# A change to a kernel

A Trainium2 kernel in Tile for eight cores. Each change is traced through the code before it is run; then its result is given, and at the end why.

## The kernel

This version passes the check below.

~~~python
import concourse.bass as bass
from concourse import mybir
from concourse.libnrt import PhysicalAddress
from concourse.kernels.custom_comms.operand import DstId, remote_transfer
from concourse.kernels.custom_comms.subchip_allgather import NODE, plan
BF = mybir.dt.bfloat16
F32 = mybir.dt.float32
A = mybir.AluOpType
F = mybir.ActivationFunctionType
BIG = 30000.0
NH = 16
NC = 8
def input_shard_spec():
    b = ("core_a", "core_b")
    return {
        "L0_attn_hidden_states": (b, None, None),
        "L0_c": (b, None),
        "L0_attn_W_z": (None, "hbm"),
        "L0_attn_W_b": (None, "hbm"),
        "L0_attn_W_a": (None, "hbm"),
        "L0_attn_W_out": ("hbm", None),
        "L0_attn_dt_bias": ("hbm",),
        "L0_attn_A_log": ("hbm",),
    }
def kernel(tc, ins, outs):
    nc = tc.nc
    V, S, G, T, D = nc.vector, nc.scalar, nc.gpsimd, nc.tensor, nc.sync
    half = nc.sync.partition_id() % 2
    x_d, c_d = ins["L0_attn_hidden_states"], ins["L0_c"]
    wqkv, cw, cb = ins["L0_attn_W_qkv"], ins["L0_attn_conv_w"], ins["L0_attn_conv_b"]
    part_d = nc.dram_tensor("part_d", [1024, 256], BF)
    import contextlib
    with contextlib.ExitStack() as es:
        pool = lambda name, bufs=1, **k: es.enter_context(tc.tile_pool(name=name, bufs=bufs, **k))
        cp = pool("const")
        dr = pool("dr", 1, space=bass.MemoryType.DRAM)
        drp = pool("drp", 2, space=bass.MemoryType.DRAM)
        ps = pool("ps", 2, space=bass.MemoryType.PSUM)
        PSN = {"x": 3, "b": 2, "y": 2}
        def psum(tag, dt=F32, cols=512):
            return ps.tile([128, cols], dt, name=tag, tag=tag, bufs=PSN[tag])
        nwp = pool("nw")
        I32 = mybir.dt.int32
        def rsqrt(out, x, n, tag="f"):
            t = nwp.tile([128, 32], I32, name="nw_t" + tag, bufs=1)
            u = nwp.tile([128, 32], F32, name="nw_u" + tag, bufs=1)
            V.tensor_scalar(t[:, 0:n], x.bitcast(I32), 1, None, A.logical_shift_right)
            V.tensor_scalar(t[:, 0:n], t[:, 0:n], -1.0, 1597463007.0, A.mult, A.add)
            y = t[:, 0:n].bitcast(F32)
            for it in range(3):
                V.tensor_tensor(u[:, 0:n], y, y, A.mult)
                V.scalar_tensor_tensor(u[:, 0:n], u[:, 0:n], -0.5, x, A.mult, A.mult)
                V.scalar_tensor_tensor(out if it == 2 else y, u[:, 0:n], 1.5, y, A.add, A.mult)
        def weave(*items):
            live = [[g, float(n), 0, bg] for g, n, bg in [(i + (False,))[:3] for i in items]]
            while any(not l[3] for l in live):
                l = min(live, key=lambda l: (l[2] + 1) / l[1])
                try:
                    next(l[0])
                    l[2] += 1
                except StopIteration:
                    live.remove(l)
        def chain(*gens):
            for g in gens:
                yield from g
        ident = cp.tile([128, 128], BF, name="ident")
        ident_f = cp.tile([128, 128], F32, name="ident_f")
        ones_b = cp.tile([128, 128], BF, name="ones_b")
        mask_big = cp.tile([128, 128], BF, name="mask_big")
        cbv = cp.tile([128, 128], BF, name="cbv")
        onehot = lambda c: ident[:, c:c + 1].to_broadcast([128, 128])
        TT = [cp.tile([128, NH, 128], BF, name=f"TT{i}") for i in range(2)]
        WS = [cp.tile([128, NH, 128], BF, name="W0")] * 2
        mask16 = cp.tile([128, 4, 16], BF, name="mask16")
        Y0 = [cp.tile([128, 8, 4, 32], BF, name=f"Y0_{i}") for i in range(2)]
        Yd = [cp.tile([128, 576], BF, name=f"Yd_{i}") for i in range(2)]
        Y2d = cp.tile([128, 576], BF, name="Y2d")
        rnP = cp.tile([128, 128], F32, name="rnP")
        rstP = cp.tile([128, 128], F32, name="rstP")
        ssb = ps.tile([128, 512], F32, name="ssb", tag="ss", bufs=1)
        d2s = [dr.tile([2, 64, 32, 32], BF, name=f"d2_{i}") for i in range(2)]
        e_d = [dr.tile([128, NH, 128], BF, name=f"e_d{n}") for n in range(NC)]
        cT = cp.tile([128, 2], BF, name="cT")
        wqk = cp.tile([128, 2, 2048], BF, name="wqk")
        wv = cp.tile([128, 2, 2048], BF, name="wv")
        wz = cp.tile([128, 2, 2048], BF, name="wz")
        wout = cp.tile([128, NH, 256], BF, name="wout")
        cwf = cp.tile([128, 32, 4], F32, name="cwf")
        cbqf = cp.tile([128, 16], F32, name="cbqf")
        hT = cp.tile([128, 2, 1027], BF, name="hT")
        modc = cp.tile([128, 4, 2], F32, name="modc")
        gbB = cp.tile([128, 256], BF, name="gbB")
        gaB = cp.tile([128, 256], F32, name="gaB")
        tails = cp.tile([128, 32, 3], BF, name="tails")
        diag = cp.tile([128, 64, 128], BF, name="diag")
        diagv = cp.tile([128, 64, 128], BF, name="diagv")
        gamC = cp.tile([128, 128], F32, name="gamC")
        dj = cp.tile([128, 128], BF, name="dj")
        neG = cp.tile([128, 128], F32, name="neG")
        rows_d = dr.tile([128, 4, 2, 128], BF, name="rows_d")
        expg_d = dr.tile([128, 128], BF, name="expg_d")
        es2 = es
        stg = es2.enter_context(tc.tile_pool(name="stg", bufs=2))
        QK, VT, AT, PT, RQ, D2, OG, OB = {}, {}, {}, {}, {}, {}, {}, {}
        def proj_raw(w, t, t0, s):
            cp_ = V.tensor_copy if s == 0 and w is wv else S.copy
            dst = stg.tile([128, 2, 259], BF, name="raw", bufs=4)
            pr = psum("y")
            for j in range(2):
                for k in range(2):
                    T.matmul(pr[:, 256 * j:256 * j + 256], lhsT=w[:, k, (t + j) * 128:(t + j) * 128 + 128],
                             rhs=hT[:, k, 3 + s * 256:3 + s * 256 + 256], start=(k == 0), stop=(k == 1))
            tl = tails[:, t0 + t:t0 + t + 2, :]
            cp_(dst[:, :, 0:3], tl)
            cp_(dst[:, :, 3:259], pr[:].rearrange("p (a b) -> p a b", a=2))
            if s < 3:
                cp_(tl, pr[:].rearrange("p (a b) -> p a b", a=2)[:, :, 253:256])
            return dst
        def proj_qk(s, gt=None):
            qk = stg.tile([128, 16, 256], BF, name="qk", bufs=3)
            QK[s] = qk
            raws = {}
            pcs = {}
            pnS = stg.tile([128, 2, 16], F32, name="pnS", bufs=1)
            def raw(t):
                raws[t] = proj_raw(wqk, t, 0, s)
                if s == 0:
                    for i in range(8):
                        V.tensor_scalar(diag[:, 4 * t + i, :], ident[:], cwf[:, t + i // 4, i % 4:i % 4 + 1], None, A.mult)
            def conv(t):
                pc = pcs[t] = psum("b" if s == 0 else "y")
                for j in range(2):
                    for i in range(4):
                        T.matmul(pc[:, 256 * j:256 * j + 256], lhsT=diag[:, 4 * (t + j) + i, :], rhs=raws[t][:, j, 3 - i:259 - i], start=(i == 0), stop=(i == 3))
            def act(t):
                for j in range(2):
                    S.activation(qk[:, t + j, :], pcs[t][:, 256 * j:256 * j + 256], F.Silu, bias=cbqf[:, t + j:t + j + 1])
            def norm(t):
                sq = stg.tile([128, 2, 256], BF, name="sqk", bufs=1)
                V.tensor_tensor(sq[:], qk[:, t:t + 2, :], qk[:, t:t + 2, :], A.mult)
                pn = psum("y")
                for cc in range(2):
                    for j in range(2):
                        c0 = cc * 2 + j
                        T.matmul(pn[:, c0:c0 + 1], lhsT=sq[:, j, cc * 128:cc * 128 + 128], rhs=ones_b[:, 0:1], start=True, stop=True)
                V.tensor_copy(pnS[:, :, t:t + 2], pn[:, 0:4].rearrange("p (a b) -> p a b", a=2))
            if s == 0:
                ops = dict(r=raw, c=conv, a=act, n=norm, g=lambda t: next(gt))
                for o in "r0 r2 r4 g g r6 c0 a0 c2 g r8 a2 c4 n0 r10 a4 c6 n2 g r12 a6 c8 n4 r14 a8 c10 n6 a10 c12 n8 a12 c14 n10 a14 n12 n14 g".split():
                    ops[o[0]](int(o[1:] or 0))
                    yield
            else:
                for t in range(0, 24, 2):
                    if t < 16:
                        raw(t)
                        yield
                    if 6 <= t <= 20:
                        conv(t - 6)
                        act(t - 6)
                        yield
                    if t >= 8:
                        norm(t - 8)
                yield
            rn0 = stg.tile([128, 2, 16], F32, name="rn0", bufs=1)
            rn1 = stg.tile([128, 2, 16], F32, name="rn1", bufs=1)
            rq = stg.tile([128, 2, 2, 8], F32, name="rq", bufs=3)
            RQ[s] = rq
            pn = pnS
            V.tensor_scalar(rn0[:, :, 0:8], pn[:, :, 0:8], 128.0, 128e-6, A.mult, A.add)
            V.tensor_scalar(rn0[:, :, 8:16], pn[:, :, 8:16], 1e-6, None, A.add)
            rsqrt(rn1[:].rearrange("p a b -> p (a b)"), rn0[:].rearrange("p a b -> p (a b)"), 32, "q")
            V.tensor_copy(rq[:, 0, :, :], rn1[:, :, 0:8])
            V.tensor_tensor(rq[:, 1, :, :], rn1[:, :, 0:8], rn1[:, :, 0:8], A.mult)
            V.tensor_copy(rnP[:, 0:16].rearrange("p (a b) -> p a b", a=2), rn1[:, :, 8:16])
            yield
            prt = psum("y")[:, 0:128]
            T.transpose(prt, rnP[:], ident_f[:])
            rT = stg.tile([128, 128], BF, name="rT", bufs=1)
            V.tensor_copy(rT[:], prt)
            yield
            for cc in range(2):
                for t in range(0, 8, 4):
                    pb = psum("y")
                    for j in range(4):
                        T.matmul(pb[:, j * 128:j * 128 + 128], lhsT=onehot(cc * 8 + t + j), rhs=rT[:], start=True, stop=True)
                    kk = qk[:, 8 + t:12 + t, cc * 128:cc * 128 + 128]
                    V.tensor_tensor(kk, kk, pb[:].rearrange("p (a b) -> p a b", a=4), A.mult)
                    yield
        with tc.tile_pool(name="setup", bufs=1) as sp:
            cbq = sp.tile([128, 16], BF, name="cbq")
            ones_f = sp.tile([128, 128], F32, name="ones_f")
            upper_f = sp.tile([128, 128], F32, name="upper_f")
            upper = sp.tile([128, 128], BF, name="upper")
            mask_t = sp.tile([128, 64], F32, name="mask_t")
            mask_u = sp.tile([128, 64], F32, name="mask_u")
            wab = sp.tile([128, 2, 32], BF, name="wab")
            cwq = sp.tile([128, 32, 4], BF, name="cwq")
            gam = sp.tile([128, 1], BF, name="gam")
            gamf = sp.tile([128, 1], F32, name="gamf")
            dtb = sp.tile([128, NH], BF, name="dtb")
            alb = sp.tile([128, NH], BF, name="alb")
            wmod = sp.tile([128, 2, 1536], BF, name="wmod")
            xt = sp.tile([128, 8, 256], BF, name="xt")
            seta = stg.tile([128, 16, 256], BF, name="qk", bufs=3)[:].rearrange("p a (b c) -> p (a b) c", b=2)
            SETS = [(seta[:, 0:16, :], seta[:, 16:32, :]),
                    tuple(stg.tile([128, NH, 128], BF, name="pP", bufs=4)[:] for _ in range(2))]
            zt = stg.tile([128, NH, 128], BF, name="at", bufs=2)
            G.memset(zt[:], 0.0)
            z_d = dr.tile([128, NH, 128], BF, name="z_d")
            D.dma_start(out=cT[:], in_=c_d[0:1, :].rearrange("o (k p) -> p (o k)", p=128))
            S.dma_start(out=xt[:], in_=x_d[0, :, :].rearrange("(t p) d -> p t d", p=128))
            D.dma_start(out=wmod[:], in_=ins["L0_wmod"][:, :].rearrange("(k p) n -> p k n", p=128))
            for j in range(2):
                D.dma_start(out=wqk[:, :, 1024 * j:1024 * j + 1024],
                            in_=wqkv[:, bass.ds(half * 1024 + 2048 * j, 1024)].rearrange("(k p) n -> p k n", p=128))
                D.dma_start(out=cwq[:, 8 * j:8 * j + 8, :],
                            in_=cw[bass.ds(half * 1024 + 2048 * j, 1024), :].rearrange("(t p) k -> p t k", p=128))
                D.dma_start(out=cbq[:, 8 * j:8 * j + 8],
                            in_=cb[bass.ds(half * 1024 + 2048 * j, 1024)].rearrange("(t p) -> p t", p=128))
            S.dma_start(out=wab[:, :, 0:16], in_=ins["L0_attn_W_a"][:, :].rearrange("(k p) n -> p k n", p=128))
            S.dma_start(out=wab[:, :, 16:32], in_=ins["L0_attn_W_b"][:, :].rearrange("(k p) n -> p k n", p=128))
            S.dma_start(out=dtb[:], in_=ins["L0_attn_dt_bias"][:].unsqueeze(0).to_broadcast([128, NH]))
            S.dma_start(out=alb[:], in_=ins["L0_attn_A_log"][:].unsqueeze(0).to_broadcast([128, NH]))
            S.dma_start(out=gam[:], in_=ins["L0_attn_norm_gamma"][:].unsqueeze(1))
            D.dma_start(out=cwq[:, 16:32, :], in_=cw[bass.ds(half * 2048 + 4096, 2048), :].rearrange("(t p) k -> p t k", p=128))
            D.dma_start(out=wv[:], in_=wqkv[:, bass.ds(half * 2048 + 4096, 2048)].rearrange("(k p) n -> p k n", p=128))
            D.dma_start(out=wout[:], in_=ins["L0_attn_W_out"][:, :].rearrange("(h p) n -> p h n", p=128))
            D.dma_start(out=z_d[:, :, :], in_=zt[:])
            D.dma_start(out=wz[:], in_=ins["L0_attn_W_z"][:, :].rearrange("(k p) n -> p k n", p=128))
            G.memset(ones_f[:], 1.0)
            G.affine_select(out=ident_f[:], in_=ones_f[:], pattern=[[-1, 128]], compare_op=A.is_equal, fill=0.0, base=0, channel_multiplier=1)
            G.affine_select(out=upper_f[:], in_=ones_f[:], pattern=[[1, 128]], compare_op=A.is_ge, fill=0.0, base=0, channel_multiplier=-1)
            G.affine_select(out=mask_t[:], in_=ones_f[:, 0:64], pattern=[[-32, 4], [0, 16]], compare_op=A.is_ge, fill=0.0, base=-16, channel_multiplier=1)
            G.affine_select(out=mask_u[:], in_=mask_t[:], pattern=[[32, 4], [0, 16]], compare_op=A.is_ge, fill=0.0, base=31, channel_multiplier=-1)
            G.tensor_copy(mask16[:].rearrange("p a b -> p (a b)"), mask_u[:])
            for t in (tails, rnP, rstP, *Y0, *Yd, Y2d):
                G.memset(t[:], 0.0)
            V.tensor_copy(ident[:], ident_f[:])
            V.tensor_copy(upper[:], upper_f[:])
            V.memset(ones_b[:], 1.0)
            V.memset(hT[:, :, 0:3], 0.0)
            V.memset(cbv[:], 0.0)
            D.dma_start(out=cbv[0:16, :], in_=cb[bass.ds(half * 2048 + 4096, 2048)].rearrange("(h c) -> h c", c=128))
            V.tensor_scalar(mask_big[:], upper[:], BIG, -BIG, A.mult, A.add)
            sc = sp.tile([128, 2], BF, name="sc")
            S.activation(sc[:], cT[:], F.Silu)
            eA = sp.tile([128, NH], F32, name="eA")
            S.activation(eA[:], alb[:], F.Exp)
            scb = sp.tile([128, 2, 128], BF, name="scb")
            V.tensor_copy(scb[:], sc[:].unsqueeze(2).to_broadcast([128, 2, 128]))
            st = sp.tile([128, 8, 6], F32, name="st")
            mv = sp.tile([128, 8, 2], F32, name="mv")
            rs = sp.tile([128, 8], F32, name="rs")
            rs0 = sp.tile([128, 8], F32, name="rs0")
            for t in range(8):
                V.bn_stats(st[:, t, :], xt[:, t, :])
                V.bn_aggr(mv[:, t, :], st[:, t, :])
            V.tensor_scalar(rs0[:], mv[:, :, 1], 1e-5, None, A.add)
            rsqrt(rs[:], rs0[:], 8)
            pm = psum("x")
            for m, blk in enumerate((0, 1, 3, 4)):
                for k2 in range(2):
                    col = m * 2 + k2
                    for k in range(2):
                        T.matmul(pm[:, col:col + 1], lhsT=wmod[:, k, blk * 256 + k2 * 128: blk * 256 + k2 * 128 + 128], rhs=sc[:, k:k + 1],
                                 start=(k == 0), stop=(k == 1))
            V.tensor_copy(modc[:].rearrange("p a b -> p (a b)"), pm[:, 0:8])
            V.tensor_scalar(modc[:, 1, :], modc[:, 1, :], 1.0, None, A.add)
            V.tensor_scalar(modc[:, 3, :], modc[:, 3, :], 1.0, None, A.add)
            xn = sp.tile([128, 8, 256], BF, name="xn")
            for g in range(2):
                for t in range(4 * g, 4 * g + 4):
                    V.tensor_scalar(xn[:, t, :], xt[:, t, :], mv[:, t, 0:1], rs[:, t:t + 1], A.subtract, A.mult)
                for k in range(2):
                    pt = psum("x", BF, 1024)
                    for t in range(4):
                        T.transpose(pt[:, t * 128:t * 128 + 128], xn[:, 4 * g + t, k * 128:k * 128 + 128], ident[:])
                    S.activation(hT[:, k, 3 + g * 512:3 + g * 512 + 512], pt[:, 0:512], F.Identity,
                                 scale=modc[:, 1, k:k + 1], bias=modc[:, 0, k:k + 1])
            V.tensor_copy(cbqf[:], cbq[:])
            V.tensor_copy(cwf[:, 0:16, :], cwq[:, 0:16, :])
            G.tensor_copy(cwf[:, 16:32, :], cwq[:, 16:32, :])
            def gates():
                pab = psum("x")
                for t in range(8):
                    for k in range(2):
                        T.matmul(pab[:, t * 32:t * 32 + 32], lhsT=hT[:, k, 3 + t * 128:3 + t * 128 + 128], rhs=wab[:, k, :],
                                 start=(k == 0), stop=(k == 1))
                ab = sp.tile([128, 8, 32], F32, name="ab")
                V.tensor_tensor(ab[:, :, 0:16], pab[:, 0:256].rearrange("p (c n) -> p c n", c=8)[:, :, 0:16],
                                dtb[:].unsqueeze(1).to_broadcast([128, 8, 16]), A.add)
                V.tensor_scalar(ab[:, :, 16:32], pab[:, 0:256].rearrange("p (c n) -> p c n", c=8)[:, :, 16:32], -1.0, None, A.mult)
                yield
                ax = sp.tile([128, 8, 32], F32, name="ax")
                V.scalar_tensor_tensor(ax[:].rearrange("p a b -> p (a b)"), ab[:].rearrange("p a b -> p (a b)"), -1.0, ab[:].rearrange("p a b -> p (a b)"), A.mult, A.min)
                S.activation(ax[:], ax[:], F.Exp)
                S.activation(ax[:], ax[:], F.Ln, bias=1.0)
                V.scalar_tensor_tensor(ab[:].rearrange("p a b -> p (a b)"), ab[:].rearrange("p a b -> p (a b)"), 0.0,
                                       ax[:].rearrange("p a b -> p (a b)"), A.max, A.add)
                gg = sp.tile([128, 8, NH], F32, name="gg")
                V.tensor_tensor(gg[:], ab[:, :, 0:16], eA[:].unsqueeze(1).to_broadcast([128, 8, NH]), A.mult)
                V.tensor_scalar(gg[:], gg[:], -1.0, -28.0, A.mult, A.max)
                yield
                gg2 = gg[:].rearrange("p a b -> p (a b)")
                pG = psum("x")
                T.matmul(pG[:, 0:128], lhsT=upper_f[:], rhs=gg2, start=True, stop=True)
                T.matmul(pG[:, 128:256], lhsT=ones_f[:], rhs=gg2, start=True, stop=True)
                Gt = sp.tile([128, 128], F32, name="Gt")
                Ct = sp.tile([128, 128], F32, name="Ct")
                lb = sp.tile([128, 8, NH], F32, name="lb")
                V.tensor_scalar(lb[:], ab[:, :, 16:32], -1.0, None, A.mult)
                V.tensor_copy(Gt[:], pG[:, 0:128])
                V.tensor_tensor(Ct[:], lb[:].rearrange("p a b -> p (a b)"), Gt[:], A.subtract)
                djf = sp.tile([128, 2, 128], F32, name="djf")
                V.tensor_copy(djf[:, 0, :], pG[:, 128:256])
                V.tensor_tensor(djf[:, 1, :], djf[:, 0, :], Ct[:], A.add)
                pT = psum("x")
                T.transpose(pT[:, 0:128], Gt[:], ident_f[:])
                T.transpose(pT[:, 128:256], Ct[:], ident_f[:])
                gT = sp.tile([128, 128], F32, name="gT")
                V.tensor_copy(gT[:], pT[:, 0:128])
                rows = sp.tile([128, 4, 2, 128], BF, name="rows")
                V.memset(rows[:].rearrange("p a b c -> p (a b c)"), 1.0)
                for q in range(2):
                    V.tensor_copy(rows[:, 2 * q, 1 - q, :], pT[:, q * 128:q * 128 + 128])
                    V.tensor_tensor(rows[:, 2 * q + 1, 1 - q, :], pT[:, q * 128:q * 128 + 128], rows[:, 2 * q, 1 - q, :], A.subtract)
                D.dma_start(out=rows_d[:, :, :, :], in_=rows[:])
                yield
                pg = psum("x")
                for m, blk in enumerate((2, 5)):
                    for k in range(2):
                        T.matmul(pg[:, m * 256:m * 256 + 256], lhsT=scb[:, k, :], rhs=wmod[:, k, blk * 256:blk * 256 + 256],
                                 start=(k == 0), stop=(k == 1))
                g0 = sp.tile([128, 512], F32, name="g0")
                g1 = sp.tile([128, 512], F32, name="g1")
                V.tensor_copy(g0[:], pg[:])
                V.tensor_scalar(g1[:], g0[:], 0.0, 2.0, A.is_ge, A.mult)
                V.scalar_tensor_tensor(g0[:], g0[:], -1.0, g0[:], A.mult, A.max)
                V.tensor_scalar(g0[:], g0[:], 0.25, None, A.max)
                V.scalar_tensor_tensor(g1[:], g1[:], -1.0, g0[:], A.add, A.mult)
                V.tensor_copy(gbB[:], g1[:, 256:512])
                V.tensor_copy(gamf[:], gam[:])
                V.tensor_copy(gaB[:], g1[:, 0:256])
                V.tensor_scalar(gamf[:], gamf[:], 0.5, None, A.mult)
                V.tensor_scalar(wout[:], wout[:], gamf[:], None, A.mult)
                for t in range(16):
                    G.tensor_tensor(diagv[:, 4 * t:4 * t + 4, :], ident[:].unsqueeze(1).to_broadcast([128, 4, 128]),
                                    cwf[:, 16 + t, :].unsqueeze(2).to_broadcast([128, 4, 128]), A.mult)
                yield
                S.activation(gamC[:], djf[:, 0, :], F.Exp)
                S.activation(dj[:], djf[:, 1, :], F.Exp)
                S.activation(neG[:], Gt[:], F.Exp)
                V.tensor_scalar(neG[:], neG[:], -1.0, None, A.mult)
                expg = sp.tile([128, 128], BF, name="expg")
                S.activation(expg[:], gT[:], F.Exp)
                D.dma_start(out=expg_d[:, :], in_=expg[:])
                yield
            with tc.manual_schedule(engines={mybir.EngineType.Activation, mybir.EngineType.PE}):
                weave((proj_qk(0, gates()), 60))
        w1 = es2.enter_context(tc.tile_pool(name="w1", bufs=2))
        So = w1.tile([128, NH, 128], BF, name="Sst", bufs=1)
        EE = {}
        def load_rows(ns):
            for n in ns:
                b = 32 * (n % 4)
                for w in range(2):
                    (D if n < 2 else G).dma_start(out=SETS[n // 4][w][b:b + 4, :, :], in_=rows_d[n * NH:n * NH + NH, :, w, :].rearrange("h r t -> r h t"))
        def decay(ns):
            for n in ns:
                el, er = SETS[n // 4]
                b = slice(32 * (n % 4), 32 * (n % 4) + 4)
                if n < 2:
                    et = EE[n] = w1.tile([128, NH, 128], BF, name="ee", bufs=2)
                else:
                    et = stg.tile([128, NH, 128], BF, name="vt", bufs=4)
                for g in range(4):
                    pe = psum("x")
                    p4 = pe[:].rearrange("p (a b) -> p a b", a=4)
                    mb = mask_big[:].unsqueeze(1).to_broadcast([128, 4, 128])
                    on_pe = n >= 2 and g % 2 == 0
                    if on_pe:
                        T.matmul(p4, lhsT=ident[:], rhs=mb, start=True, stop=False)
                    for j in range(4):
                        T.matmul(pe[:, j * 128:j * 128 + 128], lhsT=el[b, 4 * g + j, :], rhs=er[b, 4 * g + j, :], start=not on_pe, stop=(j == 3 or not on_pe))
                    if not on_pe:
                        V.tensor_tensor(p4, p4, mb, A.add)
                    S.activation(et[:, 4 * g:4 * g + 4, :].rearrange("p a b -> p (a b)"), pe[:], F.Exp)
                    yield
                if n >= 2:
                    G.dma_start(out=e_d[n][:, :, :], in_=et[:])
        def proj_v(s):
            rv = {}
            def conv(q, cc):
                if s not in VT:
                    VT[s] = [stg.tile([128, NH, 128], BF, name="vt", bufs=4) for _ in range(2)]
                vt = VT[s]
                pv = psum("y")
                for j in range(4):
                    r = rv[2 * q + j // 2]
                    T.matmul(pv[:, j * 128:j * 128 + 128], lhsT=onehot(4 * q + j), rhs=cbv[:], start=True, stop=False)
                    for i in range(4):
                        c0 = 3 + cc * 128 - i
                        T.matmul(pv[:, j * 128:j * 128 + 128], lhsT=r[:, j % 2, c0:c0 + 128], rhs=diagv[:, 16 * q + 4 * j + i, :],
                                 start=False, stop=(i == 3))
                S.activation(vt[cc][:, 4 * q:4 * q + 4, :].rearrange("p a b -> p (a b)"), pv[:], F.Silu)
            for q in range(5):
                for u in range(2):
                    if q < 4:
                        rv[2 * q + u] = proj_raw(wv, 4 * q + 2 * u, 16, s)
                        yield
                    if q > 0:
                        conv(q - 1, u)
                        yield
        def prep(n):
            s, cc = n // 2, n % 2
            if n >= 2:
                EE[n] = w1.tile([128, NH, 128], BF, name="ee", bufs=2)
                D.dma_start(out=EE[n][:], in_=e_d[n][:, :, :])
            tk = slice(cc * 128, cc * 128 + 128)
            qk = QK[s]
            at = stg.tile([128, NH, 128], BF, name="at", bufs=2)
            pP = stg.tile([128, NH, 128], BF, name="pP", bufs=4)
            AT[n], PT[n] = at, pP
            ee = EE[n]
            for g in range(4):
                pk = psum("b")
                for w in range(2):
                    for j in range(2):
                        kh = 2 * g + j
                        T.matmul(pk[:, (2 * w + j) * 128:(2 * w + j) * 128 + 128], lhsT=qk[:, 8 + kh, tk], rhs=qk[:, 8 * (1 - w) + kh, tk], start=True, stop=True)
                kks = w1.tile([128, 2, 2, 128], BF, name="kks", bufs=2)
                S.copy(kks[:].rearrange("p a b c -> p (a b c)"), pk[:])
                e4 = ee[:, 4 * g:4 * g + 4, :].rearrange("p (a b) c -> p a b c", b=2)
                for w, dst in ((0, at), (1, pP)):
                    V.tensor_tensor(dst[:, 4 * g:4 * g + 4, :].rearrange("p (a b) c -> p a b c", b=2),
                                    kks[:, w, :, :].unsqueeze(2).to_broadcast([128, 2, 2, 128]), e4, A.mult)
                yield
        def inv(n):
            E = V if n == 0 else G
            d1 = drp.tile([64, 32, 32], BF, name="d1")
            for r in range(4):
                D.dma_start(out=d1[16 * r:16 * r + 16, :, :].rearrange("h j i -> j h i"), in_=AT[n][32 * r:32 * r + 32, :, 32 * r:32 * r + 32])
            a16 = w1.tile([128, 16, 16], BF, name="a16", bufs=2)
            t16 = w1.tile([128, 16, 16], F32, name="t16", bufs=2)
            tmp = w1.tile([128, 16, 16], BF, name="tmp16", bufs=2)
            o16 = w1.tile([128, 2, 16, 16], BF, name="o16", bufs=2)
            for u in range(2):
                us = slice(16 * u, 16 * u + 16)
                D.dma_start(out=a16[64 * u:64 * u + 64, :, :], in_=d1[:, us, us])
            E.memset(t16[:], 0.0)
            E.memset(t16[:].rearrange("p a b -> p (a b)")[:, ::17], 1.0)
            yield
            for j in range(15):
                m = 15 - j
                E.tensor_tensor(tmp[:, :m, :j + 1], a16[:, j, j + 1:].unsqueeze(2).to_broadcast([128, m, j + 1]),
                                t16[:, j:j + 1, :j + 1].to_broadcast([128, m, j + 1]), A.mult)
                E.tensor_tensor(t16[:, j + 1:, :j + 1], t16[:, j + 1:, :j + 1], tmp[:, :m, :j + 1], A.subtract)
                yield
            for w in range(2):
                E.tensor_copy(o16[:, w, :, :], t16[:] if w == 0 else t16[:].rearrange("p a b -> p b a"))
                for u in range(2):
                    us = slice(16 * u, 16 * u + 16)
                    D.dma_start(out=d2s[n % 2][w, :, us, us], in_=o16[64 * u:64 * u + 64, w, :, :])
            yield
        def merge(n):
            tt, at, W, d2 = TT[n % 2], AT[n], WS[n % 2], d2s[n % 2]
            b = [slice(32 * r, 32 * r + 32) for r in range(4)]
            G.memset(W[b[1], :, 0:32], 0.0)
            for w, dst in ((0, W), (1, tt)):
                for r in range(4):
                    D.dma_start(out=dst[b[r], :, b[r]], in_=d2[w, 16 * r:16 * r + 16, :, :].rearrange("h i c -> i h c"))
            yield
            MM = lambda out, lhsT, rhs: T.matmul(out, lhsT=lhsT, rhs=rhs, start=True, stop=True)
            for step in range(6):
                for g8 in range(2):
                    half_step(step, g8, tt, at, W, MM)
                    yield
        def half_step(step, g8, tt, at, W, MM):
            b = [slice(32 * r, 32 * r + 32) for r in range(4)]
            hs = slice(g8 * 8, g8 * 8 + 8)
            hd = range(8 * g8, 8 * g8 + 8)
            y0, yd, y2 = Y0[g8], Yd[g8], Y2d
            m4 = lambda v: v.rearrange("p (m c) -> p m c", m=4)
            m2 = lambda v: v.rearrange("p (a c) -> p a c", a=2)
            ydv = yd[:, 0:512].rearrange("p (h c) -> p h c", h=8)
            y2v = y2[:, 0:512].rearrange("p (h c) -> p h c", h=8)
            if step == 0:
                p0 = psum("b")
                for i, h in enumerate(hd):
                    MM(m4(p0[:, i * 64:i * 64 + 64]), at[:, h, :], m4(W[:, h, :])[:, :, 0:16])
                V.tensor_tensor(y0[:, :, :, 0:16], p0[:].rearrange("p (h m c) -> p h m c", h=8, m=4),
                                mask16[:].unsqueeze(1).to_broadcast([128, 8, 4, 16]), A.mult)
            elif step == 1:
                pb = psum("b")
                for i, h in enumerate(hd):
                    MM(m4(pb[:, i * 64:i * 64 + 64]), tt[:, h, :], y0[:, i, :, 0:16])
                pa = psum("b")
                for i, h in enumerate(hd):
                    MM(m4(pa[:, i * 64:i * 64 + 64]), y0[:, i, :, :].rearrange("p m c -> p (m c)"), m4(tt[:, h, :])[:, :, 16:32])
                va = pa[:].rearrange("p (h m c) -> p h m c", h=8, m=4)
                vb = pb[:].rearrange("p (h m c) -> p h m c", h=8, m=4)
                for r in range(3):
                    wsl = W[b[r], hs, 32 * r:32 * r + 16]
                    V.tensor_tensor(wsl, wsl, vb[b[r], :, r, :], A.subtract)
                for r in range(4):
                    S.mul(tt[32 * r:32 * r + 16, hs, 32 * r + 16:32 * r + 32], va[32 * r:32 * r + 16, :, r, :], -1.0)
            elif step == 2:
                p1 = psum("b")
                v1 = p1[:].rearrange("p (h c) -> p h c", h=8)
                for i, h in enumerate(hd):
                    MM(m2(v1[:, i, :]), at[:, h, :], m2(W[:, h, :])[:, :, 0:32])
                V.tensor_copy(ydv[b[1], :, 0:32], v1[b[1], :, 0:32])
                V.tensor_copy(ydv[b[3], :, 32:64], v1[b[3], :, 32:64])
            elif step == 3:
                p3 = psum("b")
                v3 = p3[:, 0:256].rearrange("p (h c) -> p h c", h=8)
                for i, h in enumerate(hd):
                    MM(v3[:, i, :], tt[:, h, :], ydv[:, i, 0:32])
                p2 = psum("b")
                v2 = p2[:].rearrange("p (h c) -> p h c", h=8)
                for i, h in enumerate(hd):
                    MM(m2(v2[:, i, :]), yd[:, 64 * i:64 * i + 128], m2(tt[:, h, :])[:, :, 32:64])
                S.mul(W[b[1], hs, 0:32], v3[b[1], :, :], -1.0)
                S.mul(tt[b[0], hs, 32:64], v2[b[0], :, 0:32], -1.0)
                S.mul(tt[b[2], hs, 96:128], v2[b[1], :, 32:64], -1.0)
            elif step == 4:
                p4 = psum("b")
                v4 = p4[:].rearrange("p (h c) -> p h c", h=8)
                for i, h in enumerate(hd):
                    MM(v4[:, i, :], at[:, h, :], W[:, h, 0:64])
                S.copy(y2v[64:128, :, :], v4[64:128, :, :])
            else:
                p5 = psum("b")
                v5 = p5[:].rearrange("p (h c) -> p h c", h=8)
                for i, h in enumerate(hd):
                    MM(v5[:, i, :], y2[:, 64 * i:64 * i + 128], tt[:, h, 64:128])
                S.mul(tt[0:64, hs, 64:128], v5[0:64, :, :], -1.0)
        def seq(n):
            s, cc = n // 2, n % 2
            tk = slice(cc * 128, cc * 128 + 128)
            tt, qk, vt, pP = TT[cc], QK[s], VT[s][cc], PT[n]
            ogs = OG[n] = {}
            ktok = w1.tile([128, 8, 128], BF, name="ktok", bufs=1)
            if n < NC - 1:
                pt = psum("x", BF, 1024)
                for kh in range(8):
                    T.transpose(pt[:, kh * 128:kh * 128 + 128], qk[:, 8 + kh, tk], ident[:])
                S.copy(ktok[:].rearrange("p a b -> p (a b)"), pt[:])
            bbs, qgs, kds, rrs, uus, tzs = {}, {}, {}, {}, {}, {}
            def st0(q):
                kv = slice(2 * q, 2 * q + 2)
                if n < NC - 1:
                    kd = w1.tile([128, 4, 128], BF, name="kd", bufs=2)
                    kds[q] = kd
                    for h2 in range(2):
                        c0 = n * NH + 4 * q + h2
                        G.tensor_tensor(kd[:, h2:4:2, :], ktok[:, kv, :], dj[:, c0:c0 + 3:2].unsqueeze(2).to_broadcast([128, 2, 128]), A.mult)
                if n == 0:
                    return
                if q % 2 == 0:
                    bbs[q // 2] = w1.tile([128, 8, 128], BF, name="bb", bufs=2)
                    D.dma_start(out=bbs[q // 2][:], in_=expg_d[n * NH + 4 * q:n * NH + 4 * q + 8, :].unsqueeze(0).to_broadcast([128, 8, 128]))
                b4 = bbs[q // 2][:, 4 * (q % 2):4 * (q % 2) + 4, :].rearrange("p (a b) c -> p a b c", b=2)
                qg = qgs[q] = w1.tile([128, 4, 128], BF, name="qg", bufs=2)
                V.tensor_tensor(qg[:].rearrange("p (a b) c -> p a b c", b=2),
                                qk[:, 2 * q:2 * q + 2, tk].unsqueeze(2).to_broadcast([128, 2, 2, 128]), b4, A.mult)
            def st1(q):
                if n == 0:
                    return
                p1 = psum("x")
                for j in range(4):
                    T.matmul(p1[:, j * 128:j * 128 + 128], lhsT=qk[:, 8 + 2 * q + j // 2, tk], rhs=So[:, 4 * q + j, :], start=True, stop=True)
                rr = rrs[q] = w1.tile([128, 4, 128], BF, name="rr", bufs=2)
                for j in range(4):
                    h = 4 * q + j
                    V.scalar_tensor_tensor(rr[:, j, :], p1[:, j * 128:j * 128 + 128], neG[:, n * NH + h:n * NH + h + 1], vt[:, h, :], A.mult, A.add)
            def stz(q):
                pz = psum("x")
                for j in range(4):
                    h = 4 * q + j
                    for k in range(2):
                        T.matmul(pz[:, j * 128:j * 128 + 128], lhsT=wz[:, k, h * 128:h * 128 + 128],
                                 rhs=hT[:, k, 3 + n * 128:3 + n * 128 + 128], start=(k == 0), stop=(k == 1))
                tz = tzs[q] = w1.tile([128, 4, 128], BF, name="tz", bufs=1)
                S.activation(tz[:].rearrange("p a b -> p (a b)"), pz[:], F.Tanh, scale=0.5)
            def st2(q):
                p2 = psum("x")
                for j in range(4):
                    T.matmul(p2[:, j * 128:j * 128 + 128], lhsT=tt[:, 4 * q + j, :],
                             rhs=rrs[q][:, j, :] if n > 0 else vt[:, 4 * q + j, :], start=True, stop=True)
                uu = uus[q] = w1.tile([128, 4, 128], BF, name="uu", bufs=2)
                S.copy(uu[:].rearrange("p a b -> p (a b)"), p2[:])
            def st3(q):
                hs = slice(4 * q, 4 * q + 4)
                uu = uus[q]
                p4 = psum("x")
                for j in range(4):
                    h = 4 * q + j
                    if n > 0:
                        T.matmul(p4[:, j * 128:j * 128 + 128], lhsT=So[:, h, :], rhs=qgs[q][:, j, :], start=True, stop=False)
                    T.matmul(p4[:, j * 128:j * 128 + 128], lhsT=uu[:, j, :], rhs=pP[:, h, :], start=(n == 0), stop=True)
                sq = w1.tile([128, 4, 128], BF, name="osq", bufs=1)
                S.activation(sq[:].rearrange("p a b -> p (a b)"), p4[:], F.Square)
                og = ogs[q] = w1.tile([128, 4, 128], BF, name="og", bufs=6)
                V.scalar_tensor_tensor(og[:].rearrange("p a b -> p (a b)"), tzs[q][:].rearrange("p a b -> p (a b)"), 1.0, p4[:], A.add, A.mult)
                if n < NC - 1:
                    p3 = psum("x")
                    for j in range(4):
                        T.matmul(p3[:, j * 128:j * 128 + 128], lhsT=kds[q][:, j, :], rhs=uu[:, j, :], start=True, stop=True)
                    if n > 0:
                        for j in range(4):
                            h = 4 * q + j
                            V.scalar_tensor_tensor(So[:, h, :], So[:, h, :], gamC[:, n * NH + h:n * NH + h + 1], p3[:, j * 128:j * 128 + 128], A.mult, A.add)
                    else:
                        V.tensor_copy(So[:, hs, :].rearrange("p a b -> p (a b)"), p3[:])
                return sq
            def st4(q, sq):
                for j in range(4):
                    c0 = (n % 2) * 16 + 4 * q + j
                    T.matmul(ssb[:, c0:c0 + 1], lhsT=sq[:, j, :], rhs=ones_b[:, 0:1], start=True, stop=True)
            st0(0)
            yield
            prev = None
            for q in range(4):
                if q < 3:
                    st0(q + 1)
                st1(q)
                yield
                stz(q)
                if prev is not None:
                    st4(q - 1, prev)
                yield
                st2(q)
                yield
                prev = st3(q)
                yield
            st4(3, prev)
            yield
        def fin(n):
            rq, og = RQ[n // 2], OG[n]
            cc = n % 2
            rst0 = w1.tile([128, 8, 2], F32, name="rst0", bufs=1)
            c0 = cc * 16
            V.tensor_tensor(rst0[:], ssb[:, c0:c0 + 16].rearrange("p (a b) -> p a b", b=2), rq[:, 1, cc, :].unsqueeze(2).to_broadcast([128, 8, 2]), A.mult)
            r2 = rst0[:].rearrange("p a b -> p (a b)")
            V.tensor_scalar(r2, r2, 1.0 / 128, 1e-6, A.mult, A.add)
            rst1 = w1.tile([128, 8, 2], F32, name="rst1", bufs=1)
            rsqrt(rst1[:].rearrange("p a b -> p (a b)"), r2, 16)
            V.tensor_tensor(rstP[:, 0:16].rearrange("p (a b) -> p a b", b=2), rst1[:], rq[:, 0, cc, :].unsqueeze(2).to_broadcast([128, 8, 2]), A.mult)
            yield
            prt = ssb[:, 128:256]
            T.transpose(prt, rstP[:], ident_f[:])
            rT = w1.tile([128, 128], BF, name="rT", bufs=1)
            V.tensor_copy(rT[:], prt)
            yield
            for q in range(4):
                pb = psum("b" if n >= 6 else "x")
                for j in range(4):
                    T.matmul(pb[:, j * 128:j * 128 + 128], lhsT=onehot(4 * q + j), rhs=rT[:], start=True, stop=True)
                V.tensor_tensor(og[q][:].rearrange("p a b -> p (a b)"), og[q][:].rearrange("p a b -> p (a b)"), pb[:], A.mult)
                yield
            po = ssb[:, 256:512]
            for h in range(NH):
                T.matmul(po, lhsT=og[h // 4][:, h % 4, :], rhs=wout[:, h, :], start=(h == 0), stop=(h == NH - 1))
            ob = w1.tile([128, 256], BF, name="ob", bufs=1)
            V.tensor_tensor(ob[:], po, gaB[:], A.mult)
            OB[n] = ob
            D.dma_start(out=part_d[n * 128:n * 128 + 128, :], in_=ob[:])
            yield
        view = lambda t, a, b: t[:, a:b, :].rearrange("p a b -> p (a b)")
        wnat = view(diag, 0, 32).rearrange("p (t d) -> p t d", t=16)
        wdn = view(diag, 32, 48).rearrange("p (k n) -> p k n", k=2)
        wdT = view(diag, 48, 64).rearrange("p (i d) -> p i d", i=8)
        x1 = view(diagv, 0, 16).bitcast(F32).rearrange("p (i d) -> p i d", i=4)
        h2T = view(diagv, 16, 24).rearrange("p (k n) -> p k n", k=2)
        xn2 = view(diagv, 24, 32).rearrange("p (i d) -> p i d", i=4)
        xh = view(diagv, 32, 40).rearrange("p (i d) -> p i d", i=4)
        own = view(diagv, 40, 48).rearrange("p (i d) -> p i d", i=4)
        sgs = view(diagv, 48, 54).rearrange("p (i d) -> p i d", i=2)
        hh = wv[:].rearrange("p a b -> p (a b)")
        wguT = wqk
        def ffn_weights():
            D.dma_start(out=wnat, in_=ins["L0_ffn_w_gate_up"][:, :].rearrange("(t p) d -> p t d", p=128))
            D.dma_start(out=wdn, in_=ins["L0_ffn_w_down"][:, :].rearrange("(k p) n -> p k n", p=128))
            yield
            for i in range(0, 16, 4):
                pt = psum("y", BF, 1024)
                for k in range(2):
                    for j in range(4):
                        T.transpose(pt[:, (4 * k + j) * 128:(4 * k + j) * 128 + 128], wnat[:, i + j, k * 128:k * 128 + 128], ident[:])
                S.copy(wguT[:, :, i * 128:i * 128 + 512], pt[:].rearrange("p (k n) -> p k n", k=2))
                yield
            for i in range(0, 8, 4):
                pt = psum("y", BF, 1024)
                for j in range(4):
                    for k in range(2):
                        T.transpose(pt[:, (2 * j + k) * 128:(2 * j + k) * 128 + 128], wdn[:, k, (i + j) * 128:(i + j) * 128 + 128], ident[:])
                V.tensor_tensor(wdT[:, i:i + 4, :], pt[:].rearrange("p (i d) -> p i d", i=4), gbB[:].unsqueeze(1).to_broadcast([128, 4, 256]), A.mult)
                yield
        chip = [list(range(8))]
        same = plan(2, 0) == plan(2, 1)
        def exchange(dst, pairs):
            with tc.collective(replica_groups=chip, shared_outs=[dst], sems=2) as cc:
                passed = cc.remote_sem_update_broadcast(cc.sems[1]).ins
                for arm in tc.SwitchCoreId([mybir.EngineType.Pool], n=NODE if same else 4 * NODE):
                    me = plan(2, arm.node_id_4 & 1)[arm.pa.phys]
                    to = me.writes[1 - me.rank]
                    pa = PhysicalAddress.from_phys(to.dst)
                    for d, src in pairs:
                        cc.remote_dma_fused([remote_transfer(dst_ids=[DstId(rid=pa.rid, pnc=pa.pnc)], dma_engine_mask=to.engines,
                                                             remote_sem=cc.sems[0].sem, src=src(me.rank), dst=d)])
                cc.wait_inc(cc.sems[0], 8 * len(pairs), acquire=[dst])
                cc.wait_inc(cc.sems[1], passed.remote_sem_inc(), acquire=[dst])
        def ffn(i0, ni, recv):
            N = 128 * ni
            if ni == 3:
                for i in range(3):
                    D.dma_start(out=own[:, i, :], in_=part_d[bass.ds(half * 128 + i * 256, 128), :])
            else:
                for c in range(2):
                    D.dma_start(out=own[64 * c:64 * c + 64, 3, :], in_=part_d[bass.ds(half * 64 + 768 + 128 * c, 64), :])
            st = w1.tile([128, 3, 6], F32, name="st2", bufs=1)
            mv = w1.tile([128, 3, 2], F32, name="mv2", bufs=1)
            rs = w1.tile([128, 3], F32, name="rs2", bufs=1)
            rs0 = w1.tile([128, 3], F32, name="rs02", bufs=1)
            for i in range(ni):
                V.tensor_tensor(x1[:, i0 + i, :], xh[:, i0 + i, :], own[:, i0 + i, :], A.add)
            for i in range(ni):
                V.tensor_tensor(x1[:, i0 + i, :], x1[:, i0 + i, :], recv[:, i, :], A.add)
                V.bn_stats(st[:, i, :], x1[:, i0 + i, :])
                V.bn_aggr(mv[:, i, :], st[:, i, :])
            yield
            V.tensor_scalar(rs0[:, 0:ni], mv[:, 0:ni, 1], 1e-5, None, A.add)
            rsqrt(rs[:, 0:ni], rs0[:, 0:ni], ni, "g")
            for i in range(ni):
                V.tensor_scalar(xn2[:, i0 + i, :], x1[:, i0 + i, :], mv[:, i, 0:1], rs[:, i:i + 1], A.subtract, A.mult)
            yield
            for k in range(2):
                pt = psum("y", BF, 1024)
                for i in range(ni):
                    T.transpose(pt[:, i * 128:i * 128 + 128], xn2[:, i0 + i, k * 128:k * 128 + 128], ident[:])
                V.tensor_scalar(h2T[:, k, i0 * 128:i0 * 128 + N], pt[:, 0:N], modc[:, 3, k:k + 1], modc[:, 2, k:k + 1], A.mult, A.add)
            yield
            hv = hh[:, i0 * 1024:i0 * 1024 + 8 * N].rearrange("p (i n) -> p i n", i=8)
            step = 2 if ni == 1 else 1
            for i in range(0, 8, step):
                pgu = [psum("y"), psum("y")]
                for u in range(2):
                    for j in range(step):
                        c0 = u * 1024 + (i + j) * 128
                        for k in range(2):
                            T.matmul(pgu[u][:, j * N:j * N + N], lhsT=wguT[:, k, c0:c0 + 128], rhs=h2T[:, k, i0 * 128:i0 * 128 + N], start=(k == 0), stop=(k == 1))
                sg = sgs[:, (i // step) % 2, 0:step * N]
                S.activation(sg, pgu[0][:, 0:step * N], F.Silu)
                V.tensor_tensor(hv[:, i:i + step, :].rearrange("p a b -> p (a b)"), sg, pgu[1][:, 0:step * N], A.mult)
                yield
            for i in range(ni):
                pf = psum("y")
                for j in range(8):
                    T.matmul(pf[:, 0:256], lhsT=hv[:, j, i * 128:i * 128 + 128], rhs=wdT[:, j, :], start=(j == 0), stop=(j == 7))
                V.tensor_tensor(xn2[:, i0 + i, :], x1[:, i0 + i, :], pf[:, 0:256], A.add)
                yield
        def gather(dst, src, i0, ni):
            with tc.collective(replica_groups=chip, shared_outs=[dst], sems=1) as cc:
                inc = cc.remote_dma_broadcast_einops(dst, src, remote_sem=cc.sems[0], repeat="R p f -> S p R f")
                cc.wait_inc(cc.sems[0], inc, acquire=[dst])
            for r in range(8):
                q = D if r % 2 else S
                if ni == 3:
                    o = outs[0][r // 2, :, :].rearrange("(i h p) d -> h p i d", h=2, p=128)[r % 2, :, 0:3, :]
                    q.dma_start(out=o, in_=dst[:, r, :].rearrange("p (i d) -> p i d", i=3))
            if ni == 1:
                for h in range(2):
                    for c in range(2):
                        t0 = 768 + 128 * c + 64 * h
                        (D if c else S).dma_start(out=outs[0][:, t0:t0 + 64, :].rearrange("b p d -> p b d"), in_=dst[64 * c:64 * c + 64, h:8:2, :])
        R1 = view(diagv, 54, 60).rearrange("p (i d) -> p i d", i=3)
        R2 = view(diagv, 60, 62).rearrange("p (i d) -> p i d", i=1)
        def hp(g, off=1200):
            while True:
                with tc.high_priority(offset=off):
                    try:
                        next(g)
                    except StopIteration:
                        return
                yield
        EN = mybir.EngineType
        with tc.manual_schedule(engines={EN.Activation, EN.PE}):
            load_rows(range(2))
            for t in (*TT, WS[0]):
                D.dma_start(out=t[:], in_=z_d[:, :, :])
            for t in d2s:
                D.dma_start(out=t[:, :, :, :].rearrange("w (a b) c d -> (w a) (b c d)", a=64), in_=zt[:].rearrange("p a b -> p (a b)")[:, 0:1024])
            load_rows(range(2, 8))
            q1, v0 = proj_qk(1), proj_v(0)
            for _ in range(3):
                next(q1)
            weave((hp(decay((0, 1))), 8))
            weave((hp(prep(0)), 4))
            i0 = hp(inv(0))
            next(i0)
            weave((hp(prep(1)), 4))
            i1 = hp(inv(1))
            next(i1)
            for k in range(14):
                next(q1)
                next(i0)
            for _ in i0:
                pass
            m0 = hp(merge(0))
            next(m0)
            dk = decay(range(2, 8))
            for k in range(24):
                next(dk)
                if k < 16:
                    next(i1)
                if k in (1, 3, 5):
                    next(v0)
                if k >= 6:
                    next(q1, None)
            for _ in dk:
                pass
            weave((i1, 1), (v0, 17))
        weave((m0, 13))
        def overlap(q, v):
            for _ in range(15):
                next(q)
                yield
            for _ in range(8):
                next(v)
                yield
                next(q)
                yield
            yield from v
        def take(g, k):
            for _ in range(k):
                next(g, None)
                yield
        C = chain(overlap(proj_qk(2), proj_v(1)), overlap(proj_qk(3), proj_v(2)), proj_v(3), ffn_weights())
        Cn = [27, 12, 27, 12, 16, 9]
        pv = part_d[:, :].rearrange("(i h p) d -> h p i d", h=2, p=128)
        for n in range(NC):
            sq = hp(seq(n), 2500)
            items = [(sq, 18)]
            if n < NC - 1:
                items.append((hp(merge(n + 1)), 13))
            if n < NC - 2:
                pi = chain(prep(n + 2), inv(n + 2))
                items[1:1] = [(hp(pi), 60), (hp(take(C, Cn[n])), 30)]
            if n == 6:
                for i in range(3):
                    D.dma_start(out=xh[:, i, :], in_=x_d[0, bass.ds(half * 128 + i * 256, 128), :])
                for c in range(2):
                    D.dma_start(out=xh[64 * c:64 * c + 64, 3, :], in_=x_d[0, bass.ds(half * 64 + 768 + 128 * c, 64), :])
                weave((fin(5), 10), *[i + (True,) for i in items])
                exchange(R1, [(R1, lambda rank: pv[1 - rank, :, 0:3, :])])
                f1 = ffn(0, 3, R1)
                weave(*items, (f1, 12, True))
            elif n == 7:
                weave(*items, (hp(fin(6)), 10), (f1, 14, True))
            else:
                weave(*items, *([(hp(fin(n - 1)), 10)] if n else []))
        g1 = view(diag, 0, 48).rearrange("p (r f) -> p r f", r=8)
        weave((hp(fin(7), 2500), 7), (f1, 5, True))
        hf = lambda rank: slice(64 - 64 * rank, 128 - 64 * rank)
        exchange(R2, [(R2[0:64, 0, :], lambda rank: part_d[832 - 64 * rank:896 - 64 * rank, :]),
                      (R2[64:128, 0, :], lambda rank: part_d[960 - 64 * rank:1024 - 64 * rank, :])])
        weave((f1, 1))
        gather(g1, view(diagv, 24, 30), 0, 3)
        weave((ffn(3, 1, R2), 1))
        g2 = wz[:, 0, :].rearrange("p (r f) -> p r f", r=8)
        gather(g2, view(diagv, 30, 32), 3, 1)
~~~

## The check

Each version is built for the chip and then run in the instruction-level simulator with its race detector on. The run must end, and the outputs must be finite and agree with the reference within bounds. A version can fail by a data race, a semaphore race, a deadlock, NaN or inf, wrong values, a read of memory that it has not written, or a refusal by the build. The simulator fills memory that was never written with NaN and refuses most reads of bytes that still belong to an earlier tile. Tile gives a tile its slot at its first write; tiles of one tag take their slots in the order in which the code first writes them, while other ready work may be reordered; a deadlock over slots is found when the kernel is built.

## Change 1, to the kernel above

~~~diff
--- before.py
+++ after.py
@@ -836,8 +836,8 @@
             for _ in range(k):
                 next(g, None)
                 yield
-        C = chain(overlap(proj_qk(2), proj_v(1)), overlap(proj_qk(3), proj_v(2)), proj_v(3), ffn_weights())
-        Cn = [27, 12, 27, 12, 16, 9]
+        C = chain(overlap(proj_qk(2), proj_v(1)), proj_v(2), overlap(proj_qk(3), proj_v(3)), ffn_weights())
+        Cn = [27, 12, 16, 23, 16, 9]
         pv = part_d[:, :].rearrange("(i h p) d -> h p i d", h=2, p=128)
         for n in range(NC):
             sq = hp(seq(n), 2500)
~~~

### Trace

1. The diff, hunk by hunk.
- `C`: order changes from overlap(qk2,v1), overlap(qk3,v2), v3 to overlap(qk2,v1), v2, overlap(qk3,v3). It touches tags `raw`, `qk`, `vt`, `rq`, PSUM `y`, `tails`, `rnP`.
- `Cn`: trips 2 and 3 go from 27, 12 to 16, 23. No new buffer or semaphore.

2. Yield counts. `proj_qk(s>0)`: 8 raw yields, 8 conv yields, one after the loop (17), one after `rnP` (18), one after `rT` (19), then four `kk` scalings (20 to 23). `proj_v`: 8 raw and 8 conv, 16. `overlap`: 15 q, then eight (v, q) pairs, then 8 v: 39. The old sum before the FFN is 27+12+27+12+16 = 94; the new is 27+12+16+23+16 = 94. `next(q)` is called exactly 23 times, so no StopIteration escapes. Totals agree and `ffn_weights` still starts at n=5.

3. `tails`: is the history order kept? qk uses columns 0..15 and v 16..31. For each, s=2 still precedes s=3, and `if s < 3` guards the write. Closed.

4. Tag `vt`, 4 slots. VT[2] is first written in trip n=2, over VT[0], last read by `seq(1)`. VT[3] moves earlier: n=3 takes 23 steps, 15 q then four pairs, so v reaches step 4 (raw, raw, raw, `conv(0, 0)`). That writes `vt[0]` of VT[3]. Can it deadlock against `seq(3)`? `seq(2)` used VT[1][0] in the preceding trip, so a slot is freed by earlier work; `seq(3)` reads VT[1][1], whose replacement `conv(0, 1)` is v step 6, in n=4. No cycle appears.

5. Tag `qk`, 3 slots: QK0, seta, QK1, QK2, QK3 keep their order. QK3 takes QK0's slot in n=3 instead of n=2; QK0's readers are preps 0 and 1 and seqs 0 and 1. Closed. `rq` has 3 slots; RQ[3] takes RQ[0], last read by `fin(1)` in trip n=2. q step 18 falls in n=3, so that closes too.

6. Who consumes VT[2]? `seq(4)` in n=4; `proj_v(2)` ends in n=2. VT[3] is used by `seq(6)`; it ends with trip n=4. Closed.

7. Who consumes QK[3]? `prep(n + 2)` with n=4 is `prep(6)`, s=3, cc=0. It reads `lhsT=qk[:, 8 + kh, tk]` for all eight kh, plus the q half. Is k already scaled by `V.tensor_tensor(kk, kk, pb..., A.mult)`? Old plan: q step 23 falls at overlap step 31, within n=3 (27+12), so yes. New plan: after 23 overlap steps, q has done 15+4 = 19. `rT` exists, but none of the four `kk` scalings has been written. They fall in n=4.

8. Order inside n=4. `weave` picks the least (count+1)/weight. `pi` has weight 60, `take(C, 16)` weight 30, and `items[1:1]` puts pi first on ties. The order between these two is:
- 1/60: prep g0.
- 2/60 = 1/30: tie, prep g1, then take 1 = v step 5.
- 3/60: prep g2.
- 4/60 = 2/30: tie, prep g3, then take 2 = q step 20.

So all four groups of `prep(6)` are emitted before q step 20 (cc=0, heads 0..3) and q step 21 (heads 4..7).

9. Could Tile reorder this into correctness? It tracks RAW, WAR and WAW from the access history of the code. The prep matmuls precede the scaling write, so the scaling is a WAR successor and waits for them. `hp` changes priority, not that edge. The bytes read are defined: the Silu activations of q steps up to 16 wrote them. Hence no race, no unwritten read, no deadlock: merely unnormalised k.

10. Effect. `AT[6]` gets k·kᵀ without the two factors of the key norm (one factor survives on neither side), and `PT[6]` gets q·k without the key factor. Later `seq(6)` reads k after scaling, so the two halves of chunk 6 disagree. The wrong inverse alters `uu`, and through `p3` the state for chunk 7. `fin` normalises o per token and head, but the error is in the mixture of tokens, not only a scale.

11. `prep(7)` runs in n=5, after q step 23 in n=4, so its k is scaled. The output gate is held at magnitude at least 0.25 by `V.tensor_scalar(g0[:], g0[:], 0.25, None, A.max)`, so the error in tokens 768 to 1023 reaches the output.

12. Weighing: the stale read of k in `prep(6)` is fixed by emission order, on every schedule. Unscaled keys could make the triangular inverse grow towards inf; the input magnitudes are not printed, and the decay factors damp it, so finite wrong numbers are the likelier form. Forecast: wrong values, with NaN or inf as the lesser possibility.

Verdict before the run: it gives wrong values (chance of passing: 3 in 100).

### Result

The version produced NaN or inf.

~~~text
concourse.bass_interp.WorkerFailure: Worker process crashed during simulation: 4 (exit code 1), 6 (exit code 1)
Worker 4 raised bass_rust.NonfiniteError: dt.float32@x_7007_set:[[512, 128], [1, 512]]_acted has 136 nonfinite elements, 0.20751953125%
(The other workers' errors are in this exception's `raised`, and on stderr.)
~~~

## Trying a fix

Steps 7 and 8 found it: `prep(6)` reads `QK[3]` before the four `kk` scalings. The 136 nonfinite elements on worker 4 are likely step 12's inverse growing. The first four entries of `Cn` sum to 78; q step 23 needs 39 + 16 + 31 = 86.

~~~diff
--- before.py
+++ after.py
@@ -838,5 +838,5 @@
                 yield
         C = chain(overlap(proj_qk(2), proj_v(1)), proj_v(2), overlap(proj_qk(3), proj_v(3)), ffn_weights())
-        Cn = [27, 12, 16, 23, 16, 9]
+        Cn = [27, 12, 16, 31, 8, 9]
         pv = part_d[:, :].rearrange("(i h p) d -> h p i d", h=2, p=128)
         for n in range(NC):
~~~

Trip 3 now reaches overlap step 31, so all `kk` scalings precede `prep(6)`, and the first five entries still sum to 94. The new risk is tag `vt`: v step 6 now writes `VT[3][1]` in trip 3, over the slot that `seq(3)` still reads. That write waits, but nothing in `seq(3)` needs `proj_v(3)` or PSUM tag `y`, so no cycle is expected. A pass is likely. Chance of passing: 88 in 100.

The patched version passed the check.

The run confirms that emitting all `kk` scalings of `QK[3]` before `prep(6)` ends the failure; it does not show where the nonfinite values arose, and the patched version was not run on a chip. The patch cures the fault and keeps the new order of `C`. It raises trip 3 from 23 steps to 31 and lowers trip 4 from 16 to 8. By count, 82 steps before trip 4 would cover cc=0; that is untested.

## Why change 1 failed

The rule comes from the code: `prep(n + 2)` at n=4 reads `QK[3]` with `tk` covering cc=0, so q steps 20 and 21 have to be emitted first. Steps 22 and 23 feed `prep(7)`. Tile keeps reads and writes of the same bytes in the order of the code, so a late scaling waits for the early read. In the original kernel the first two trips of the last `overlap`, 27+12 steps, already passed its step 31 by the end of n=3.

On a chip the same unscaled keys would be used, because the wrong order is the program's own dependency order; the result would be harmed there too (not run).

The trace in hindsight. Steps 7 to 9 found the cause, and their counts hold. Step 12 chose the wrong symptom: "the decay factors damp it, so finite wrong numbers are the likelier form". The log decay is never positive, so the factors do not exceed one, but no line shows that they are small enough: the inputs' sizes are not printed, and `V.tensor_scalar(gg[:], gg[:], -1.0, -28.0, A.mult, A.max)` only limits how negative the log decay gets. It forces no decay.

Step 10 stopped at "The wrong inverse alters `uu`" and did not follow magnitudes. The printed recurrence, a product of `a16` and `t16` into `tmp` and then `E.tensor_tensor(t16[:, j + 1:, :j + 1], ..., A.subtract)`, and the `merge` products multiply entries of `AT[6]` with no bound. Normalised keys keep k·k within about one; raw keys need not. Then `F.Square` doubles the exponent. Those lines left overflow at least as open as finite wrong numbers; without the input sizes neither was certain.

The trace named no second fault, and the patched version showed none.

To carry over. When hand-counted generator steps are redistributed, check at each trip that the producer's last in-place write of the bytes read precedes the first consumer that needs the final value, not only that totals match. If a normalisation is skipped ahead of a triangular inverse, follow the growth through every product and square before forecasting finite values.
